# A change to a kernel

A Trainium2 kernel in Tile for eight cores. Each change is traced through the code before it is run; then its result is given, and at the end why.

## The inputs

From the reference program:

~~~python
kernel_name = 'mk_audio_tower_d1_tok_audfeat768_r4_e9f6dd'
~~~

The reference program's inputs, by name, type and shape, before any split over the cores:

~~~text
x: bfloat16 [8, 1024, 192]
L0_tok_w: bfloat16 [192, 1]
L0_tok_b: bfloat16 [1]
L0_attn_Wq: bfloat16 [4, 192, 192]
L0_attn_bq: bfloat16 [4, 192]
L0_attn_Wk: bfloat16 [4, 192, 192]
L0_attn_bk: bfloat16 [4, 192]
L0_attn_Wv: bfloat16 [4, 192, 192]
L0_attn_bv: bfloat16 [4, 192]
L0_attn_Wc: bfloat16 [4, 192, 192]
L0_attn_bc: bfloat16 [4, 192]
L0_attn_Wo: bfloat16 [4, 192, 192]
L0_attn_bo: bfloat16 [4, 192]
L0_attn_g1: bfloat16 [4, 192]
L0_attn_b1: bfloat16 [4, 192]
L0_attn_Wi: bfloat16 [4, 192, 768]
L0_attn_bi: bfloat16 [4, 768]
L0_attn_Wo2: bfloat16 [4, 768, 192]
L0_attn_bo2: bfloat16 [4, 192]
L0_attn_g2: bfloat16 [4, 192]
L0_attn_b2: bfloat16 [4, 192]
L0_ffn_enc_w: bfloat16 [192, 64]
L0_ffn_enc_b: bfloat16 [64]
L0_ffn_sw_w: bfloat16 [64, 8]
L0_ffn_sw_b: bfloat16 [8]
L0_ffn_w1: bfloat16 [8, 192, 64]
L0_ffn_b1: bfloat16 [8, 64]
L0_ffn_w2: bfloat16 [8, 64, 192]
L0_ffn_b2: bfloat16 [8, 192]
~~~

## The kernel

This version passes the check below.

~~~python
import math
from concourse import bass, mybir
import concourse.tile as tile
F32 = mybir.dt.float32
BF = mybir.dt.bfloat16
HF = mybir.dt.float16
I32 = mybir.dt.int32
AF = mybir.ActivationFunctionType
ALU = mybir.AluOpType
AX = mybir.AxisListType
L, H, D, DH, F = 4, 12, 192, 16, 768
NTOK, S = 1024, 717
NB = 6
HW = (384, 333)
QS = 384
ROWS = (128, 128, 128, 128, 128, 77)
SHIFT = 16.0
HP = 6
def input_shard_spec():
    return {"x": (("core_a", "core_b", "hbm"), None, None)}
class K:
    def __init__(self, tc, ins, outs):
        self.tc, self.nc, self.ins, self.outs = tc, tc.nc, ins, outs
    def mm(self, out, lhsT, rhs, start, stop):
        self.nc.tensor.matmul(out, lhsT=lhsT, rhs=rhs, start=start, stop=stop)
    def tr_(self, out, in_, ident):
        self.nc.tensor.transpose(out, in_, ident)
    def st(self, shape, dt, name):
        return self.cp.tile(shape, dt, name=name)
    def t_bank(self):
        return self.pp.tile([128, 512], F32, tag="t", bufs=2, name="t_ps")
    def s_bank(self):
        return self.pp.tile([128, 2, 512], F32, tag="s", bufs=2, name="s_ps")
    def tr_bank(self, dt):
        return self.pp.tile([128, 1024], dt, tag="tr", bufs=1, name="tr_ps")
    def dma(self, out, in_):
        if self.early:
            self.ndma += 1
            self.nc.sync.dma_start(out=out, in_=in_)
        else:
            self.nc.gpsimd.dma_start(out=out, in_=in_)
    def weight_tiles(self):
        w = {}
        for nm, shape in (("WA", [128, 2, D]), ("WB", [128, 2, D]), ("SA", [128, 2, D]), ("SB", [128, 2, D]),
                          ("PA", [128, 2, 3, 128]), ("PB", [128, 2, 3, 128]), ("WoA", [128, D]), ("WoB", [128, D]), ("RBo", [128, D]),
                          ("RBo2", [128, D]), ("WiA", [128, F]), ("WiB", [128, F]), ("W2", [128, 6, D])):
            w[nm] = self.st(shape, BF, "w" + nm)
        z = self.nc.gpsimd
        for nm in ("WB", "SB", "WoB", "RBo", "RBo2", "WiB"):
            z.memset(w[nm][0:64], 0.0)
        for nm in ("PA", "PB"):
            z.memset(w[nm][:], 0.0)
        for m, v in ((0, -4.0 * SHIFT), (1, 1.0)):
            z.memset(w["PB"][0:1, m].rearrange("p g (a d) -> p (g a) d", a=4)[:, :, 16:17], v)
        for nm in ("RBo", "RBo2"):
            z.memset(w[nm][64:128, 0:128], 0.0)
            self.nc.gpsimd.tensor_copy(w[nm][64:128, 128:192], self.idf[64:128, 64:128])
        self.w = w
    def load_proj(self, l):
        ins, dma, w = self.ins, self.dma, self.w
        for tA, tB, names in (("SA", "SB", "qk"), ("WA", "WB", "cv")):
            for m, nm in enumerate(names):
                a = ins["L0_attn_W" + nm]
                dma(w[tA][:, m], a[l, 0:128, :])
                dma(w[tB][64:128, m], a[l, 128:192, :])
                dma(w[tB][0:1, m], ins["L0_attn_b" + nm][l:l + 1, :])
        for src, dst in ((w["SA"], w["PA"]), (w["SB"], w["PB"])):
            for m in range(2):
                self.nc.gpsimd.tensor_copy(dst[:, m].rearrange("p g (a d) -> p (g a) d", a=4)[:, :, 0:DH],
                                           src[:, m].rearrange("p (h d) -> p h d", d=DH))
    def load_ffn(self, l):
        ins, dma, w = self.ins, self.dma, self.w
        dma(w["WoA"][:], ins["L0_attn_Wo"][l, 0:128, :])
        dma(w["WoB"][64:128], ins["L0_attn_Wo"][l, 128:192, :])
        dma(w["RBo"][0:1], ins["L0_attn_bo"][l:l + 1, :])
        dma(w["WiA"][:], ins["L0_attn_Wi"][l, 0:128, :])
        dma(w["WiB"][64:128], ins["L0_attn_Wi"][l, 128:192, :])
        dma(w["RBo2"][0:1], ins["L0_attn_bo2"][l:l + 1, :])
        dma(w["W2"][:], ins["L0_attn_Wo2"][l].rearrange("(k p) n -> p k n", p=128))
    def load(self):
        nc, ins = self.nc, self.ins
        st = self.st
        self.early, self.ndma, self.ahead = True, 0, 100
        ab = [t[:].rearrange("p r h c -> p (r h c)") for t in self.E1AB]
        gg = [t[:].rearrange("p r h c -> p (r h c)") for t in self.G]
        self.x_sb = ab[0].bitcast(BF)[:, 0:8 * D].rearrange("p (j d) -> p j d", j=8)
        self.oh = [ab[1 + j // 3].bitcast(BF)[:, (j % 3) * 768:(j % 3 + 1) * 768] for j in range(8)]
        self.sB = ab[4][:, 0:2048].bitcast(F32)
        self.sS = ab[5][:, 0:2048].bitcast(F32)
        self.jk = [gg[0][:, 0:1024], gg[1][:, 0:1024], gg[2][:, 0:1024], gg[3][:, 0:1024]]
        self.m2 = gg[0][:, 1024:2048].rearrange("p (a b) -> p a b", a=8)
        self.iota = gg[1].bitcast(HF)[:, 1024:1792]
        self.w_b = gg[2][:, 1024:1024 + D]
        xv = ins["x"][0].rearrange("(p j) d -> p j d", j=8)
        nc.sync.dma_start(out=self.x_sb[:, 0:4], in_=xv[:, 0:4])
        nc.scalar.dma_start(out=self.w_b, in_=ins["L0_tok_w"][:, 0].partition_broadcast(128))
        nc.sync.dma_start(out=self.x_sb[:, 4:8], in_=xv[:, 4:8])
        self.tokb = st([128, 1], BF, "tokb")
        nc.scalar.dma_start(out=self.tokb[:], in_=ins["L0_tok_b"][:].partition_broadcast(128))
        self.qM = st([128, 3, 4, QS], HF, "qM")
        self.cM = st([128, 3, 4, QS], BF, "cM")
        nc.vector.memset(self.qM[:], 0.0)
        self.idf = st([128, 128], F32, "idf")
        nc.gpsimd.memset(self.idf[:], 0.0)
        nc.gpsimd.affine_select(out=self.idf[:], in_=self.idf[:], pattern=[[-1, 128]], compare_op=ALU.not_equal,
                                fill=1.0, base=0, channel_multiplier=1)
        self.idh = st([128, 128], HF, "idh")
        self.idb = st([128, 128], BF, "idb")
        nc.gpsimd.tensor_copy(self.idh[:], self.idf[:])
        nc.gpsimd.tensor_copy(self.idb[:], self.idf[:])
        nc.gpsimd.memset(self.m2, 0.5)
        nc.gpsimd.affine_select(out=self.m2, in_=self.m2, pattern=[[0, 8], [-1, 128]], compare_op=ALU.is_gt,
                                fill=-0.5, base=0, channel_multiplier=1)
        self.m8 = st([128, 8, 8], F32, "m8")
        nc.gpsimd.memset(self.m8[:], 1.0)
        nc.gpsimd.affine_select(out=self.m8[:], in_=self.m8[:], pattern=[[1, 8], [-1, 8]], compare_op=ALU.is_gt,
                                fill=0.0, base=0, channel_multiplier=0)
        nc.gpsimd.iota(self.iota, pattern=[[1, 768]], base=0, channel_multiplier=0, allow_small_or_imprecise_dtypes=True)
        self.negI = st([128, 128], BF, "negI")
        nc.gpsimd.tensor_scalar(self.negI[:], self.idf[:], -1.0, None, op0=ALU.mult)
        self.ones1 = st([128, 1], F32, "ones1")
        nc.gpsimd.memset(self.ones1[:], 1.0)
        self.mhalf = st([128, 3], F32, "mhalf")
        nc.gpsimd.memset(self.mhalf[:], -0.5)
        self.iota8 = st([128, 3, 8], F32, "iota8")
        nc.gpsimd.iota(self.iota8[:], pattern=[[0, 3], [1, 8]], base=0, channel_multiplier=0, allow_small_or_imprecise_dtypes=True)
    def load2(self):
        nc, ins, st = self.nc, self.ins, self.st
        dma = self.dma
        nc.gpsimd.memset(self.cM[:], 0.0)
        self.weight_tiles()
        self.load_proj(0)
        self.load_ffn(0)
        z = nc.gpsimd
        self.RX = st([128, D], BF, "RX")
        z.memset(self.RX[:], 0.0)
        z.tensor_copy(self.RX[64:128, 128:192], self.idf[64:128, 64:128])
        pv = st([64, 128], BF, "pvrows")
        pw = st([32, 128], BF, "pwrows")
        nc.gpsimd.memset(pv[:], 0.0)
        nc.gpsimd.memset(pw[:], 0.0)
        dma(pv[0:24, :], ins["L0_attn_bi"][:, :].rearrange("l (k p) -> (l k) p", p=128))
        for i, nm in enumerate(("g1", "b1", "g2", "b2")):
            a = ins["L0_attn_" + nm]
            dma(pv[24 + 4 * i:28 + 4 * i, :], a[:, 0:128])
            dma(pw[4 * i:4 * i + 4, 64:128], a[:, 128:192])
        dma(pv[40:44, :], ins["L0_ffn_b1"][:, :].rearrange("(c e) r -> c (e r)", e=2))
        dma(pw[16:17, 0:64], ins["L0_ffn_enc_b"][:].unsqueeze(0))
        self.pvrows, self.pwrows = pv, pw
        self.encA = st([128, 64], BF, "encA")
        self.encB = st([128, 64], BF, "encB")
        z.memset(self.encB[0:64], 0.0)
        dma(self.encA[:], ins["L0_ffn_enc_w"][0:128, :])
        dma(self.encB[64:128], ins["L0_ffn_enc_w"][128:192, :])
        self.sw = st([65, 8], BF, "sw")
        dma(self.sw[0:64, :], ins["L0_ffn_sw_w"][:, :])
        dma(self.sw[64:65, :], ins["L0_ffn_sw_b"][:].unsqueeze(0))
        self.w1A = st([128, 8, 64], BF, "w1A")
        self.w1B = st([128, 8, 64], BF, "w1B")
        z.memset(self.w1B[0:64], 0.0)
        w1 = ins["L0_ffn_w1"]
        dma(self.w1A[:], w1[:, 0:128, :].rearrange("e d r -> d e r"))
        dma(self.w1B[64:128], w1[:, 128:192, :].rearrange("e d r -> d e r"))
        self.w2 = st([128, 4, D], BF, "w2")
        dma(self.w2[:], ins["L0_ffn_w2"][:, :, :].rearrange("(c e) r d -> (e r) c d", e=2))
        self.b2 = st([8, D], BF, "b2")
        dma(self.b2[:], ins["L0_ffn_b2"][:, :])
        z = nc.gpsimd
        self.xT = [(st([128, QS], HF, f"xTA{h}"), st([128, QS], HF, f"xTB{h}")) for h in range(2)]
        self.aT = [(st([128, QS], HF, "aTA"), st([128, QS], HF, "aTB"))] * 2
        self.cxT = [(st([128, QS], HF, "cxTA"), st([128, QS], HF, "cxTB"))] * 2
        self.hT = [st([128, 6, QS], HF, "hT")] * 2
        for A, B in (self.xT[0], self.xT[1], self.aT[0]):
            z.memset(A[:, 320:], 0.0)
            z.memset(B[:], 0.0)
            z.memset(B[0:1, :], 1.0)
        z.memset(self.cxT[0][0][:, 320:], 0.0)
        z.memset(self.cxT[0][1][:], 0.0)
        k1, c1, v1 = st([128, 3, QS], HF, "kTB"), st([128, 3, QS], BF, "cTB"), st([128, 3, H, 17], HF, "VB")
        self.kT = [[st([128, 3, QS], HF, f"kTA{p}"), k1] for p in range(2)]
        self.qT = [st([128, 3, QS], HF, f"qT{h}") for h in range(2)]
        z.memset(self.qT[1][:, :, 320:], 0.0)
        self.cT = [[st([128, 3, QS], BF, f"cTA{p}"), c1] for p in range(2)]
        self.V = [[st([128, 3, H, 17], HF, f"VA{p}"), v1] for p in range(2)]
        for p in range(2):
            for h in range(2 - p):
                z.memset(self.V[p][h][:, :, :, 16:17], 2.0)
                if h:
                    z.memset(self.kT[p][h][:, :, 320:], 0.0)
                    z.memset(self.cT[p][h][:, :, 320:], 0.0)
        self.cn = st([128, 3, H, 32], BF, "cn")
        z.memset(self.cn[:, :, :, 16:], 0.0)
        self.recs = st([128, L, 2, HP, 12], F32, "recs")
        self.h_nat = st([128, NB, D], BF, "h_nat")
        self.out_nat = st([128, NB, D], BF, "out_nat")
    def e_tiles(self):
        st = lambda sh, dt, nm: self.ep.tile(sh, dt, name=nm)
        z = self.nc.gpsimd
        self.E2AA = [st([128, 3, 2, QS], BF, f"E2AA{i}") for i in range(HP)]
        self.E1AA = [st([128, 2, 768], HF, f"E1AA{i}") for i in range(HP)]
        self.ET = [st([128, 12, 128], HF, f"ET{i}") for i in range(6)]
        self.E1AB = [st([128, 3, 2, QS], HF, f"E1AB{i}") for i in range(HP)]
        self.G = [st([128, 3, 2, QS], BF, f"G{i}") for i in range(4)]
        self.E2BA = self.E2AB = [self.G[0], self.G[2]]
        self.E2BB = [self.G[1], self.G[3]]
        self.E1BB = [st([128, 2, 768], HF, f"E1BB{i}") for i in range(2)]
        for t in self.E1BB:
            z.memset(t[:], 1.0)
    def pad_cols(self):
        for t in self.E1AB + self.G:
            self.nc.gpsimd.memset(t[:, :, :, 332:], 1.0)
    def e1tba(self, i):
        return self.G[2 * i + 1][:].bitcast(HF).rearrange("p r h (l k) -> p (r h l) k", l=3)
    def consts2(self):
        nc = self.nc
        self.sel = self.st([8, 512], BF, "sel")
        nc.gpsimd.memset(self.sel[:], 1.0)
        nc.gpsimd.affine_select(out=self.sel[:], in_=self.sel[:], pattern=[[1, 512]], compare_op=ALU.is_ge,
                                fill=0.0, base=0, channel_multiplier=-64)
        nc.gpsimd.affine_select(out=self.sel[:], in_=self.sel[:], pattern=[[-1, 512]], compare_op=ALU.is_ge,
                                fill=0.0, base=63, channel_multiplier=64)
        tr = self.tr_bank(BF)
        self.tr_(tr[:, 0:64], self.pvrows[:, :], self.idb[0:64, 0:64])
        self.tr_(tr[:, 64:96], self.pwrows[:, :], self.idb[0:32, 0:32])
        self.pc = self.st([128, 64], F32, "pc")
        self.pd = self.st([128, 32], F32, "pd")
        nc.vector.tensor_copy(self.pc[:], tr[:, 0:64])
        nc.vector.tensor_copy(self.pd[:], tr[:, 64:96])
    def select(self):
        nc, wp = self.nc, self.wp
        s = wp.tile([128, 8], F32, name="s", bufs=1)
        for j in range(8):
            nc.vector.scalar_tensor_tensor(self.jk[j % 4][:, 0:D], self.x_sb[:, j], 1.0, self.w_b, op0=ALU.mult, op1=ALU.mult,
                                           accum_out=s[:, j:j + 1])
        nc.vector.tensor_scalar(s[:], s[:], self.tokb[:], None, op0=ALU.add)
        sB = self.sB.rearrange("p (a b) -> p a b", a=8)
        nc.vector.tensor_copy(sB, s[:].unsqueeze(2).broadcast_to([128, 8, 128]))
        ns = wp.tile([128, 8], F32, name="ns", bufs=1)
        nc.vector.tensor_scalar(ns[:], s[:], -1.0, None, op0=ALU.mult)
        srow = self.s_bank()
        sr = srow[:].rearrange("p a b -> p (a b)")
        for j in range(8):
            self.tr_(sr[:, j * 128:(j + 1) * 128], sB[:, j], self.idf[:])
        sS = self.sS
        nc.vector.tensor_copy(sS, sr)
        SS = wp.tile([128, 8], F32, name="SS", bufs=1)
        TC = wp.tile([128, 8], F32, name="TC", bufs=1)
        for j in range(8):
            nc.scalar.activation(self.jk[j % 2], sr, AF.Sign, bias=ns[:, j:j + 1], accum_out=SS[:, j:j + 1])
            nc.vector.scalar_tensor_tensor(self.jk[2 + j % 2], sS, s[:, j:j + 1], self.m2.rearrange("p a b -> p (a b)"),
                                           op0=ALU.is_equal, op1=ALU.mult, accum_out=TC[:, j:j + 1])
        eq = wp.tile([128, 8, 8], F32, name="eq", bufs=1)
        nc.vector.tensor_tensor(eq[:], s[:].unsqueeze(2).broadcast_to([128, 8, 8]),
                                s[:].unsqueeze(1).broadcast_to([128, 8, 8]), op=ALU.is_equal)
        nc.vector.tensor_tensor(eq[:], eq[:], self.m8[:], op=ALU.mult)
        cr = wp.tile([128, 8], F32, name="cr", bufs=1)
        nc.vector.tensor_reduce(cr[:], eq[:], axis=AX.X, op=ALU.add)
        nc.vector.tensor_tensor(TC[:], TC[:], cr[:], op=ALU.add)
        rank = wp.tile([128, 8], F32, name="rank", bufs=1)
        nc.vector.tensor_scalar(SS[:], SS[:], 0.5, 512.0, op0=ALU.mult, op1=ALU.add)
        nc.vector.tensor_tensor(rank[:], SS[:], TC[:], op=ALU.add)
        for half in range(2):
            for j in range(8):
                hs = slice(half * QS, half * QS + QS)
                nc.vector.tensor_scalar(self.oh[j][:, hs], self.iota[:, hs], rank[:, j:j + 1], None, op0=ALU.is_equal)
    def pick(self, half):
        nc = self.nc
        ys = [self.t_bank(), self.t_bank()]
        for lb in range(3):
            y = ys[lb // 2][:, (lb % 2) * D:(lb % 2 + 1) * D]
            b = half * 3 + lb
            for j in range(8):
                self.mm(y, self.oh[j][:, b * 128:(b + 1) * 128], self.x_sb[:, j], j == 0, j == 7)
        hn = self.h_nat[:, half * 3:half * 3 + 3]
        nc.vector.tensor_copy(hn[:, 0:2], ys[0][:, 0:2 * D].rearrange("p (a d) -> p a d", a=2))
        nc.vector.tensor_copy(hn[:, 2], ys[1][:, 0:D])
        self.ln_T([hn[:, 0], hn[:, 1], hn[:, 2]], half, 1e-5, None, self.xT[half])
    def ln_T(self, ys, half, eps, gb, dst):
        nc, wp = self.nc, self.wp
        n = HW[half]
        st6 = wp.tile([128, 3, 6], F32, name="st6", bufs=2)
        mv = wp.tile([128, 3, 2], F32, name="mv", bufs=2)
        for lb in range(3):
            nc.vector.bn_stats(st6[:, lb], ys[lb])
        for lb in range(3):
            nc.vector.bn_aggr(mv[:, lb], st6[:, lb])
        rstd = wp.tile([128, 3], F32, name="rstd", bufs=2)
        nc.gpsimd.tensor_scalar(rstd[:], mv[:, :, 1], eps, None, op0=ALU.add)
        nc.gpsimd.tensor_tensor(rstd[:], rstd[:], self.mhalf[:], op=ALU.pow)
        z = wp.tile([128, 3, D], HF, name="z16", bufs=2)
        for lb in range(3):
            nc.vector.tensor_scalar(z[:, lb], ys[lb], mv[:, lb, 0:1], rstd[:, lb:lb + 1],
                                    op0=ALU.subtract, op1=ALU.mult)
        self.toT(z, half, gb, dst)
    def toT(self, z, half, gb, dst):
        nc = self.nc
        n = HW[half]
        tr = self.tr_bank(HF)
        for lb in range(3):
            nr = ROWS[half * 3 + lb]
            self.tr_(tr[:, lb * 128:lb * 128 + nr], z[0:nr, lb, 0:128], self.idh[0:nr, 0:nr])
            self.tr_(tr[:, 384 + lb * 128:384 + lb * 128 + nr], z[0:nr, lb, 64:192], self.idh[0:nr, 0:nr])
        if gb is None:
            nc.vector.tensor_copy(dst[0][:, 0:n], tr[:, 0:n])
            nc.vector.tensor_copy(dst[1][64:128, 0:n], tr[64:128, 384:384 + n])
        else:
            l, gi = gb
            a, b = 24 + 4 * gi + l, 28 + 4 * gi + l
            nc.vector.tensor_scalar(dst[0][:, 0:n], tr[:, 0:n], self.pc[:, a:a + 1], self.pc[:, b:b + 1],
                                    op0=ALU.mult, op1=ALU.add)
            a, b = 4 * gi + l, 4 * gi + 4 + l
            nc.vector.tensor_scalar(dst[1][64:128, 0:n], tr[64:128, 384:384 + n], self.pd[64:128, a:a + 1], self.pd[64:128, b:b + 1],
                                    op0=ALU.mult, op1=ALU.add)
    def qkvc(self, l, half):
        nc, wp, w = self.nc, self.wp, self.w
        p = l % 2
        n = HW[half]
        xA, xB = self.xT[half]
        cn, V = self.cn, self.V[p][half]
        craw = wp.tile([128, 3, D], BF, name="craw", bufs=1)
        sqc = wp.tile([128, 3, D], BF, name="sqc", bufs=1)
        nrm = wp.tile([128, 3, H], F32, name="nrm", bufs=2)
        hd = lambda a: a.rearrange("p (h d) -> p h d", d=DH)
        first = l == 0 and half == 0
        evac = nc.scalar.copy if first else nc.vector.tensor_copy
        def keys(m, dst):
            for g in range(3):
                t = self.t_bank()
                self.mm(t[:, 0:n], w["PA"][:, m, g], xA[:, 0:n], True, False)
                self.mm(t[:, 0:n], w["PB"][:, m, g], xB[:, 0:n], False, True)
                evac(dst[:, g, 0:n], t[:, 0:n])
        with self.tc.high_priority(offset=self.ahead):
            ts = [self.t_bank(), self.t_bank()]
            ys = [ts[lb // 2][:, (lb % 2) * D:(lb % 2 + 1) * D] for lb in range(3)]
            for lb in range(3):
                cs = slice(lb * 128, lb * 128 + 128)
                self.mm(ys[lb], xA[:, cs], w["WA"][:, 0], True, False)
                self.mm(ys[lb], xB[:, cs], w["WB"][:, 0], False, True)
                evac(craw[:, lb], ys[lb])
                nc.vector.tensor_tensor(sqc[:, lb], craw[:, lb], craw[:, lb], op=ALU.mult)
                nc.vector.tensor_reduce(nrm[:, lb], hd(sqc[:, lb]), axis=AX.X, op=ALU.add)
            nf = nrm[:].rearrange("p b h -> p (b h)")
            y = wp.tile([128, 36], F32, name="nwt", bufs=2)
            tt = wp.tile([128, 36], F32, name="tt", bufs=2)
            nc.vector.tensor_scalar(y[:].bitcast(I32), nf.bitcast(I32), -0.5, 1597463007.0, op0=ALU.mult, op1=ALU.add)
            for _ in range(2):
                nc.vector.scalar_tensor_tensor(tt[:], nf, -0.5, y[:], op0=ALU.mult, op1=ALU.mult)
                nc.vector.tensor_tensor(tt[:], tt[:], y[:], op=ALU.mult)
                nc.vector.scalar_tensor_tensor(y[:], tt[:], 1.5, y[:], op0=ALU.add, op1=ALU.mult)
            nc.vector.tensor_tensor(cn[:, :, :, 0:DH], craw[:].rearrange("p b (h d) -> p b h d", d=DH),
                                    y[:].rearrange("p (b h) -> p b h", h=H).unsqueeze(3).broadcast_to([128, 3, H, DH]),
                                    op=ALU.mult)
        yield
        keys(1, self.kT[p][half])
        yield
        self.transpose_c(l, half)
        yield
        keys(0, self.qT[half])
        yield
        ts = [self.t_bank(), self.t_bank()]
        ys = [ts[lb // 2][:, (lb % 2) * D:(lb % 2 + 1) * D] for lb in range(3)]
        for lb in range(3):
            cs = slice(lb * 128, lb * 128 + 128)
            self.mm(ys[lb], xA[:, cs], w["WA"][:, 1], True, False)
            self.mm(ys[lb], xB[:, cs], w["WB"][:, 1], False, True)
        nc.vector.tensor_copy(V[:, 0:2, :, 0:DH], ts[0][:, 0:2 * D].rearrange("p (b h d) -> p b h d", b=2, d=DH))
        nc.vector.tensor_copy(V[:, 2, :, 0:DH], hd(ts[1][:, 0:D]))
        yield
    def transpose_c(self, l, half):
        nc, n = self.nc, HW[half]
        for gs in ((0, 1), (2,)):
            tr = self.tr_bank(BF)
            for gi, g in enumerate(gs):
                for lb in range(3):
                    nr = ROWS[half * 3 + lb]
                    self.tr_(tr[:, gi * QS + lb * 128:gi * QS + lb * 128 + nr],
                             self.cn[0:nr, lb, 4 * g:4 * g + 4].rearrange("p h d -> p (h d)"), self.idb[0:nr, 0:nr])
            ng = len(gs)
            nc.vector.tensor_copy(self.cT[l % 2][half][:, gs[0]:gs[0] + ng, 0:n],
                                  tr[:, 0:ng * QS].rearrange("p (t q) -> p t q", t=ng)[:, :, 0:n])
    def masks(self, which, l, half):
        src = self.qT[half] if which == "q" else self.cT[l % 2][half]
        dst = self.qM if which == "q" else self.cM
        for g in range(3):
            for a in range(4):
                ps = slice(32 * a, 32 * a + 32)
                self.nc.vector.tensor_copy(dst[ps, g, a], src[ps, g])
    def hsl(self, hp, hh):
        return hp // 2, 2 * (hp % 2) + hh
    def smm(self, out, lhsT, rhs, start, stop):
        with self.tc.high_priority(offset=self.ahead):
            self.mm(out, lhsT, rhs, start, stop)
    def sc2(self, l, hp, kh, qh, dst):
        p, n = l % 2, HW[qh]
        for rl in range(3):
            s = self.s_bank()
            for hh in range(2):
                g, a = self.hsl(hp, hh)
                self.smm(s[:, hh, 0:n], self.kT[p][kh][:, g, rl * 128:rl * 128 + 128],
                        self.qM[:, g, a, 0:n], True, True)
            self.nc.scalar.activation(dst[:, rl, :, 0:n], s[:, :, 0:n], AF.Exp, scale=0.25)
            yield
    def sc1(self, l, hp, kh, qh, dst):
        p, n = l % 2, HW[qh]
        if kh != qh:
            for rl in range(3):
                s = self.s_bank()
                for hh in range(2):
                    g, a = self.hsl(hp, hh)
                    self.smm(s[:, hh, 0:n], self.cT[p][kh][:, g, rl * 128:rl * 128 + 128],
                            self.cM[:, g, a, 0:n], True, True)
                self.nc.scalar.activation(dst[:, rl, :, 0:n], s[:, :, 0:n], AF.Exp, scale=-1.0)
                yield
            return
        s = self.s_bank()
        for hh in range(2):
            g, a = self.hsl(hp, hh)
            self.smm(s[:, hh, 0:n], self.cT[p][kh][:, g, 0:128], self.cM[:, g, a, 0:n], True, True)
        self.nc.scalar.activation(dst[:, :, 0:n], s[:, :, 0:n], AF.Exp, scale=-1.0)
        yield
        s = self.s_bank()
        for hh in range(2):
            g, a = self.hsl(hp, hh)
            self.smm(s[:, hh, 0:256], self.cT[p][kh][:, g, 128:256], self.cM[:, g, a, 128:384], True, True)
            self.smm(s[:, hh, 256:n], self.cT[p][kh][:, g, 256:384], self.cM[:, g, a, 256:n], True, True)
        self.nc.scalar.activation(dst[:, :, QS:QS + n], s[:, :, 0:n], AF.Exp, scale=-1.0)
        yield
    def sym(self, src, dst, nblk):
        self.nc.sync.dma_start_transpose(out=dst, in_=src)
    def pv(self, l, hp, qh, m):
        nc, p = self.nc, l % 2
        i2 = hp % 2
        acc = self.accs[:, hp % 2]
        av = acc[:, 0:204].rearrange("p (m l h d) -> p m l h d", h=2, l=3, m=2)
        for lb in range(3):
            for hh in range(2):
                h = 2 * hp + hh
                cs = slice(lb * 128, lb * 128 + 128)
                ops = []
                for r in range(NB):
                    kh, rl = r // 3, r % 3
                    kr = ROWS[r]
                    late = 0
                    if m == 1:
                        e = ((self.E2AA[hp], self.E2AB[i2]), (self.E2BA[i2], self.E2BB[i2]))[kh][qh][0:kr, rl, hh, cs]
                    elif kh == qh:
                        if rl <= lb:
                            src = (self.E1AA[hp], self.E1BB[i2])[qh]
                            o = (0, 384, 640)[rl] + (lb - rl) * 128
                            e = src[0:kr, hh, o:o + 128]
                        else:
                            src = self.ET[hp if qh == 0 else 4 + i2]
                            e = src[0:kr, hh * 6 + {(1, 0): 1, (2, 0): 2, (2, 1): 4}[(rl, lb)]]
                            late = 1
                    elif kh == 0:
                        e = self.E1AB[hp][0:kr, rl, hh, cs]
                    else:
                        e = self.e1tba(i2)[0:kr, (lb * 2 + hh) * 3 + rl]
                        late = 2
                    ops.append((late, r, e, self.V[p][kh][0:kr, rl, h]))
                ops.sort(key=lambda o: o[:2])
                for i, (_, _, a, b) in enumerate(ops):
                    self.mm(av[:, m, lb, hh], a, b, i == 0, i == len(ops) - 1)
            yield
        if m:
            self.pvdone.add((l, hp, qh, m))
            return
        a0 = av[:, 0].rearrange("p l h d -> p l (h d)")
        nc.vector.scalar_tensor_tensor(a0, self.V[p][qh][:, :, 2 * hp:2 * hp + 2].rearrange("p l h d -> p l (h d)"),
                                       1.0 - math.exp(-1.0), a0, op0=ALU.mult, op1=ALU.add)
        af = acc[:, 0:204].rearrange("p (c d) -> p c d", d=17)
        rec = self.recs[:, l, qh, hp]
        nc.vector.reciprocal(rec, af[:, :, 16])
        cm = self.wp.tile([128, 2, 3, 2 * DH], F32, name="cm", bufs=2)
        nc.vector.tensor_tensor(cm[:].rearrange("p m l (h d) -> p (m l h) d", h=2), af[:, :, 0:DH],
                                rec.unsqueeze(2).broadcast_to([128, 12, DH]), op=ALU.mult)
        nc.vector.tensor_tensor(self.ctx[qh][:, :, 2 * hp * DH:(2 * hp + 2) * DH], cm[:, 0], cm[:, 1], op=ALU.add)
    def tail(self, l, half):
        nc, wp = self.nc, self.wp
        n = HW[half]
        cA, cB = self.cxT[half]
        self.toT(self.ctx[half], half, None, (cA, cB))
        yield
        xA, xB = self.xT[half]
        aA, aB = self.aT[half]
        ts = [self.t_bank(), self.t_bank()]
        ys = [ts[lb // 2][:, (lb % 2) * D:(lb % 2 + 1) * D] for lb in range(3)]
        for lb in range(3):
            cs = slice(lb * 128, lb * 128 + 128)
            self.mm(ys[lb], xB[:, cs], self.w["RBo"][:], True, False)
            self.mm(ys[lb][:, 0:128], xA[:, cs], self.idb[:], False, False)
            self.mm(ys[lb], cA[:, cs], self.w["WoA"][:], False, False)
            self.mm(ys[lb], cB[:, cs], self.w["WoB"][:], False, True)
        yield
        self.ln_T(ys, half, 1e-12, (l, 0), (aA, aB))
        yield from self.pad(14)
        hT = self.hT[half]
        for k in range(6):
            t = self.t_bank()
            self.mm(t[:, 0:n], self.w["WiA"][:, k * 128:k * 128 + 128], aA[:, 0:n], True, False)
            self.mm(t[:, 0:n], self.w["WiB"][:, k * 128:k * 128 + 128], aB[:, 0:n], False, True)
            nc.scalar.activation(hT[:, k, 0:n], t[:, 0:n], AF.Gelu, bias=self.pc[:, l * 6 + k:l * 6 + k + 1])
        yield
        ts = [self.t_bank(), self.t_bank()]
        ys = [ts[lb // 2][:, (lb % 2) * D:(lb % 2 + 1) * D] for lb in range(3)]
        for lb in range(3):
            cs = slice(lb * 128, lb * 128 + 128)
            self.mm(ys[lb], aB[:, cs], self.w["RBo2"][:], True, False)
            self.mm(ys[lb][:, 0:128], aA[:, cs], self.idb[:], False, False)
            for k in range(6):
                self.mm(ys[lb], hT[:, k, cs], self.w["W2"][:, k], False, k == 5)
        yield
        self.ln_T(ys, half, 1e-12, (l, 2), (xA, xB))
        yield
    def moe(self, half):
        nc, wp = self.nc, self.wp
        n = HW[half]
        xA, xB = self.xT[half]
        tA, tB = self.aT[half]
        ts = [self.t_bank(), self.t_bank()]
        ys = [ts[lb // 2][:, (lb % 2) * D:(lb % 2 + 1) * D] for lb in range(3)]
        for lb in range(3):
            cs = slice(lb * 128, lb * 128 + 128)
            self.mm(ys[lb], self.idb[:], self.h_nat[:, half * 3 + lb], True, False)
            self.mm(ys[lb][:, 0:128], xA[:, cs], self.idb[:], False, False)
            self.mm(ys[lb], xB[:, cs], self.RX[:], False, True)
        h2 = self.E2AA[half][:].rearrange("p a b c -> p (a b c)")[:, 0:6 * D].bitcast(F32).rearrange("p (a d) -> p a d", a=3)
        yield from self.pad(4)
        nc.scalar.activation(h2[:, 0:2].rearrange("p a d -> p (a d)"), ts[0][:, 0:2 * D], AF.Copy)
        nc.scalar.activation(h2[:, 2], ts[1][:, 0:D], AF.Copy)
        self.ln_T([h2[:, lb] for lb in range(3)], half, 1e-5, None, (tA, tB))
        yield from self.pad(4)
        t = self.t_bank()
        self.mm(t[0:64, 0:n], self.encA[:], tA[:, 0:n], True, False)
        self.mm(t[0:64, 0:n], self.encB[:], tB[:, 0:n], False, True)
        e1 = self.E1AA[2 + half][:].rearrange("p a b -> p (a b)")
        eT = e1[0:65, 0:QS]
        nc.gpsimd.memset(eT[64:65, :], 1.0)
        nc.gpsimd.memset(eT[0:64, 320:], 0.0)
        nc.vector.tensor_scalar(eT[0:64, 0:n], t[0:64, 0:n], self.pd[0:64, 16:17], None, op0=ALU.add)
        t = self.t_bank()
        for lb in range(3):
            self.mm(t[:, lb * 8:lb * 8 + 8], eT[:, lb * 128:lb * 128 + 128], self.sw[:], True, True)
        lg = wp.tile([128, 3, 8], F32, name="lg", bufs=2)
        nc.vector.tensor_copy(lg[:].rearrange("p a e -> p (a e)"), t[:, 0:24])
        mx = wp.tile([128, 3], F32, name="mx", bufs=2)
        nc.vector.tensor_reduce(mx[:], lg[:], axis=AX.X, op=ALU.max)
        df = wp.tile([128, 3, 8], F32, name="df", bufs=2)
        mxb = mx[:].unsqueeze(2).broadcast_to([128, 3, 8])
        nc.vector.tensor_tensor(df[:], lg[:], mxb, op=ALU.subtract)
        ex = wp.tile([128, 3, 8], F32, name="ex", bufs=2)
        yield from self.pad(6)
        nc.scalar.activation(ex[:].rearrange("p a e -> p (a e)"), df[:].rearrange("p a e -> p (a e)"), AF.Exp)
        sm = wp.tile([128, 3], F32, name="sm", bufs=2)
        nc.vector.tensor_reduce(sm[:], ex[:], axis=AX.X, op=ALU.add)
        nc.vector.reciprocal(sm[:], sm[:])
        ix = wp.tile([128, 3, 8], F32, name="ix", bufs=2)
        nc.vector.tensor_scalar(ix[:], df[:], 0.0, 100.0, op0=ALU.is_lt, op1=ALU.mult)
        nc.vector.tensor_tensor(ix[:], ix[:], self.iota8[:], op=ALU.add)
        mi = wp.tile([128, 3], F32, name="mi", bufs=2)
        nc.vector.tensor_reduce(mi[:], ix[:], axis=AX.X, op=ALU.min)
        nc.vector.tensor_tensor(ix[:], ix[:], mi[:].unsqueeze(2).broadcast_to([128, 3, 8]), op=ALU.is_equal)
        gt = wp.tile([128, 3, 8], HF, name="gt", bufs=2)
        nc.vector.tensor_tensor(gt[:], ix[:], sm[:].unsqueeze(2).broadcast_to([128, 3, 8]), op=ALU.mult)
        tr = self.tr_bank(HF)
        for lb in range(3):
            self.tr_(tr[0:8, lb * 128:lb * 128 + 128], gt[:, lb], self.idh[:])
        gT = e1[0:8, QS:2 * QS]
        nc.vector.tensor_copy(gT, tr[0:8, 0:QS])
        yield from self.pad(6)
        hg = self.E1AA[half][:].rearrange("p a (b c) -> p (a b) c", b=2)
        nc.gpsimd.memset(hg[:, :, 320:], 0.0)
        for c in range(4):
            t = self.t_bank()
            self.mm(t[:, 0:n], self.w1A[:, 2 * c:2 * c + 2].rearrange("p e r -> p (e r)"), tA[:, 0:n], True, False)
            self.mm(t[:, 0:n], self.w1B[:, 2 * c:2 * c + 2].rearrange("p e r -> p (e r)"), tB[:, 0:n], False, True)
            h1 = e1[:, (2 + c % 2) * QS:(3 + c % 2) * QS]
            nc.scalar.activation(h1[:, 0:n], t[:, 0:n], AF.Gelu, bias=self.pc[:, 40 + c:41 + c])
            t = self.t_bank()
            self.mm(t[:, 0:n], self.sel[:, c * 128:c * 128 + 128], gT[:, 0:n], True, True)
            nc.vector.tensor_tensor(hg[:, c, 0:n], h1[:, 0:n], t[:, 0:n], op=ALU.mult)
        ts = [self.t_bank(), self.t_bank()]
        ys = [ts[lb // 2][:, (lb % 2) * D:(lb % 2 + 1) * D] for lb in range(3)]
        for lb in range(3):
            cs = slice(lb * 128, lb * 128 + 128)
            self.mm(ys[lb], gT[:, cs], self.b2[:], True, False)
            for c in range(4):
                self.mm(ys[lb], hg[:, c, cs], self.w2[:, c], False, c == 3)
        yield
        on = self.out_nat[:, half * 3:half * 3 + 3]
        nc.vector.tensor_tensor(on[:, 0:2].rearrange("p a d -> p (a d)"), ts[0][:, 0:2 * D],
                                h2[:, 0:2].rearrange("p a d -> p (a d)"), op=ALU.add)
        nc.vector.tensor_tensor(on[:, 2], ts[1][:, 0:D], h2[:, 2], op=ALU.add)
    def run(self):
        tc = self.tc
        with tc.sbuf_pool(name="const", bufs=1) as self.cp, \
                tc.sbuf_pool(name="work", bufs=2) as self.wp, tc.psum_pool(name="psum", bufs=1) as self.pp:
            with tc.sbuf_pool(name="E", bufs=1) as self.ep:
                self.bg, self.pvq, self.ctx, self.pvdone = [], [], [None, None], set()
                with tc.manual_schedule(engines={mybir.EngineType.Activation}):
                    self.accs = self.pp.tile([128, 2, 256], F32, tag="pv", bufs=1, name="pv_ps")
                    self.e_tiles()
                    self.load()
                    self.select()
                    self.load2()
                    self.pick(0)
                    for _ in self.qkvc(0, 0):
                        pass
                    self.early = False
                    self.bg.append(self.second_half())
                    for l in range(L):
                        self.layer(l)
                    self.bg_flush()
                with tc.If(self.check()):
                    self.slow()
            self.gather()
    def check(self):
        nc, wp = self.nc, self.wp
        r = self.recs[:].rearrange("p l q h c -> p (l q h c)")
        n = L * 2 * HP * 12
        ge = self.E2AA[4][:].rearrange("p a b c -> p (a b c)")[:, 0:n]
        le = self.E2AA[5][:].rearrange("p a b c -> p (a b c)")[:, 0:n]
        cnt = wp.tile([128, 1], F32, name="cnt", bufs=1)
        nc.vector.tensor_scalar(ge, r, 1e-30, None, op0=ALU.is_ge)
        nc.vector.scalar_tensor_tensor(le, r, 1e20, ge, op0=ALU.is_le, op1=ALU.mult, accum_out=cnt[:])
        t = self.t_bank()
        self.mm(t[0:1, 0:1], cnt[:], self.ones1[:], True, True)
        flag = wp.tile([1, 1], I32, name="flag", bufs=1)
        nc.vector.tensor_scalar(flag[:], t[0:1, 0:1], float(128 * n), None, op0=ALU.is_lt)
        return nc.values_load(flag[0:1, 0:1], min_val=0, max_val=1) > 0
    def slow(self):
        nc, wp = self.nc, self.wp
        run = lambda g: [None for _ in g]
        for half in range(2):
            hn = self.h_nat[:, half * 3:half * 3 + 3]
            self.ln_T([hn[:, lb] for lb in range(3)], half, 1e-5, None, self.xT[half])
        for l in range(L):
            self.load_proj(l)
            self.load_ffn(l)
            for half in range(2):
                run(self.qkvc(l, half))
            for half in range(2):
                ctx = self.ctx[half] = wp.tile([128, 3, D], HF, name=f"ctx{half}", bufs=1)
                for lb in range(3):
                    for h in range(H):
                        for m in range(2):
                            self.slow_rows(l, half, lb, h, m, ctx)
                run(self.tail(l, half))
        for half in range(2):
            run(self.moe(half))
    def slow_rows(self, l, half, lb, h, m, ctx):
        nc, wp, p = self.nc, self.wp, l % 2
        g, ps = h // 4, slice(32 * (h % 4), 32 * (h % 4) + 32)
        nr = ROWS[half * 3 + lb]
        cs = slice(lb * 128, lb * 128 + nr)
        q = (self.cT[p][half], self.qT[half])[m]
        ks = (self.cT, self.kT)[m][p]
        s = self.s_bank()[:].rearrange("p a b -> p (a b)")[0:nr]
        diag = lb * 128 + half * QS
        for o, kh, a, b in ((0, 0, 0, 384), (384, 1, 0, 128), (512, 1, 128, 333)):
            eye = m == 0 and o <= diag < o + b - a
            self.mm(s[:, o:o + b - a], q[ps, g, cs], ks[kh][ps, g, a:b], True, not eye)
            if eye:
                self.mm(s[:, diag:diag + nr], self.negI[0:nr, 0:nr], self.idb[0:nr, 0:nr], False, True)
        sc = (-1.0, 0.25)[m]
        mx = wp.tile([128, 1], F32, name="smx", bufs=2)
        nc.vector.tensor_reduce(mx[0:nr], s[:, 0:S], axis=AX.X, op=(ALU.min, ALU.max)[m])
        nc.vector.tensor_scalar(mx[0:nr], mx[0:nr], -sc, None, op0=ALU.mult)
        i = (h * 2 + m) % 2
        e = self.E1AB[2 * m + i][:].rearrange("p a b c -> p (a b c)")[:, 0:768]
        nc.gpsimd.memset(e, 0.0)
        nc.scalar.activation(e[0:nr, 0:S], s[:, 0:S], AF.Exp, bias=mx[0:nr], scale=sc)
        et = self.G[2 * m + i][:].rearrange("p a b c -> p (a b c)").bitcast(HF)[:, 0:768].rearrange("p (b q) -> p b q", b=6)
        self.sym(e, et, 6)
        t = self.t_bank()
        for r in range(NB):
            kr = ROWS[r]
            self.mm(t[:, 0:17], et[0:kr, r], self.V[p][r // 3][0:kr, r % 3, h], r == 0, r == NB - 1)
        rc = wp.tile([128, 1], F32, name="src", bufs=2)
        nc.vector.reciprocal(rc[:], t[:, 16:17])
        o = ctx[:, lb, h * DH:(h + 1) * DH]
        if m == 0:
            nc.vector.tensor_scalar(o, t[:, 0:DH], rc[:], None, op0=ALU.mult)
        else:
            nc.vector.scalar_tensor_tensor(o, t[:, 0:DH], rc[:], o, op0=ALU.mult, op1=ALU.add)
    def second_half(self):
        self.consts2()
        yield
        self.pick(1)
        yield
        yield from self.qkvc(0, 1)
        self.pad_cols()
    def pad(self, n):
        for _ in range(n):
            yield
    def fill(self, gen):
        for _ in gen:
            self.pv_step(self.pvrate)
            self.bg_step()
    def pv_step(self, n=1):
        while self.pvq and n:
            try:
                next(self.pvq[0])
                n -= 1
            except StopIteration:
                self.pvq.pop(0)
    def pv_until(self, *key):
        while key not in self.pvdone:
            self.pv_step()
    def pv_flush(self):
        self.pv_step(10 ** 6)
    def bg_step(self):
        while self.bg:
            try:
                w = next(self.bg[0])
            except StopIteration:
                self.bg.pop(0)
                continue
            break
    def bg_flush(self):
        self.pv_flush()
        while self.bg:
            for _ in self.bg.pop(0):
                pass
    def post(self, l, half):
        while self.pvq:
            yield
        yield from self.tail(l, half)
        if l < L - 1:
            yield from self.qkvc(l + 1, half)
        else:
            yield from self.moe(half)
    def layer(self, l):
        self.masks("c", l, 0)
        self.masks("q", l, 0)
        self.pvrate = 3
        for hp in range(HP):
            self.fill(self.sc1(l, hp, 0, 0, self.E1AA[hp]))
            self.sym(self.E1AA[hp][:].rearrange("p h c -> p (h c)"), self.ET[hp][:], 12)
            self.fill(self.sc2(l, hp, 0, 0, self.E2AA[hp]))
        self.bg_flush()
        if l:
            self.load_ffn(l)
        if l < L - 1:
            self.load_proj(l + 1)
        self.masks("c", l, 1)
        self.pvrate = 1
        self.ctx[0] = self.wp.tile([128, 3, D], HF, name="ctx0", bufs=1)
        def ab(hp):
            i2 = hp % 2
            for rl, _ in enumerate(self.sc1(l, hp, 0, 1, self.E1AB[hp])):
                self.sym(self.E1AB[hp][:, rl].rearrange("p h c -> p (h c)"), self.e1tba(i2)[:, rl * 6:rl * 6 + 6], 6)
                self.pv_step(self.pvrate)
                self.bg_step()
        def ba(hp):
            self.fill(self.sc2(l, hp, 1, 0, self.E2BA[hp % 2]))
        ba(0)
        for hp in range(HP):
            self.pvq.append(self.pv(l, hp, 0, 1))
            if hp < HP - 1:
                ba(hp + 1)
            if hp:
                self.pvq.append(self.pv(l, hp - 1, 0, 0))
            self.pv_until(l, hp, 0, 1)
            ab(hp)
        self.pvq.append(self.pv(l, HP - 1, 0, 0))
        self.masks("q", l, 1)
        self.ctx[1] = self.wp.tile([128, 3, D], HF, name="ctx1", bufs=1)
        self.bg.append(self.post(l, 0))
        def bb(hp):
            i2 = hp % 2
            self.fill(self.sc1(l, hp, 1, 1, self.E1BB[i2]))
            self.sym(self.E1BB[i2][:].rearrange("p h c -> p (h c)"), self.ET[4 + i2][:], 12)
        bb(0)
        for hp in range(HP):
            self.fill(self.sc2(l, hp, 0, 1, self.E2AB[hp % 2]))
            self.fill(self.sc2(l, hp, 1, 1, self.E2BB[hp % 2]))
            self.pv_flush()
            if hp < HP - 1:
                bb(hp + 1)
            self.pvq += [self.pv(l, hp, 1, 1), self.pv(l, hp, 1, 0)]
        self.bg_flush()
        self.bg.append(self.post(l, 1))
    def gather(self):
        tc, nc = self.tc, self.nc
        gp = self.tc.sbuf_pool(name="gath", bufs=1)
        every = gp.__enter__().tile([128, 8, NB * D], BF, name="every")
        mine = self.out_nat
        with tc.collective(replica_groups=[list(range(8))], shared_outs=[every[:]], sems=1) as cc:
            (recv,) = cc.sems
            cc.remote_dma_broadcast_einops(every[:], mine[:].rearrange("p b d -> p (b d)"), remote_sem=recv,
                                           repeat="R p f -> S p R f")
            cc.wait_inc(recv, 16, acquire=[every[:]])
        out = self.outs[0]
        ev = every[:].rearrange("p r (b d) -> p r b d", b=NB)
        for r in range(8):
            eng = (nc.sync, nc.scalar, nc.gpsimd)[r % 3]
            eng.dma_start(out=out[r, 0:640, :].rearrange("(b p) d -> p b d", p=128), in_=ev[:, r, 0:5])
            eng.dma_start(out=out[r, 640:S, :], in_=ev[0:77, r, 5])
        gp.__exit__(None, None, None)
def kernel(tc, ins, outs):
    K(tc, ins, outs).run()
~~~

## The check

Each version is built for the chip and then run in the instruction-level simulator with its race detector on. The run must end, and the outputs must be finite and agree with the reference within bounds. A version can fail by a data race, a semaphore race, a deadlock, NaN or inf, wrong values, a read of memory that it has not written, or a refusal by the build. The simulator fills memory that was never written with NaN and refuses most reads of bytes that still belong to an earlier tile. Tile gives a tile its slot at its first write; tiles of one tag take their slots in the order in which the code first writes them, while other ready work may be reordered; a deadlock over slots is found when the kernel is built. The race detector takes semaphore waits and drains, with what follows from them, as order. Queue order serves between TensorE's matmuls and transposes, except in the row-tile case below; on another engine it does not order a compute instruction's write after an earlier compute instruction's read, whatever the distance. It also counts as data races, when nothing orders them, two engines on one PSUM bank and 32-partition quadrant, reads included; two matmuls from different row tiles of one tiling mode into one bank and quadrant; and two Pool instructions in which different Q7 cores both read or both write the same 16 partitions, the cores being counted from each operand's start partition. A wait on an engine's compute instruction covers its earlier compute instructions. Most reads of SBUF or PSUM bytes last written under another tensor's name are refused, padding included.

## Change 1, to the kernel above

~~~diff
--- before.py
+++ after.py
@@ -14,7 +14,7 @@
 HW = (384, 333)
 QS = 384
 ROWS = (128, 128, 128, 128, 128, 77)
-SHIFT = 16.0
+SHIFT = 32.0
 HP = 6
 def input_shard_spec():
     return {"x": (("core_a", "core_b", "hbm"), None, None)}
@@ -621,12 +621,12 @@
         ge = self.E2AA[4][:].rearrange("p a b c -> p (a b c)")[:, 0:n]
         le = self.E2AA[5][:].rearrange("p a b c -> p (a b c)")[:, 0:n]
         cnt = wp.tile([128, 1], F32, name="cnt", bufs=1)
-        nc.vector.tensor_scalar(ge, r, 1e-30, None, op0=ALU.is_ge)
-        nc.vector.scalar_tensor_tensor(le, r, 1e20, ge, op0=ALU.is_le, op1=ALU.mult, accum_out=cnt[:])
+        nc.vector.tensor_scalar(ge, r, 1e-33, None, op0=ALU.is_ge)
+        nc.vector.scalar_tensor_tensor(le, r, 1e30, ge, op0=ALU.is_le, op1=ALU.mult, accum_out=cnt[:])
         t = self.t_bank()
         self.mm(t[0:1, 0:1], cnt[:], self.ones1[:], True, True)
         flag = wp.tile([1, 1], I32, name="flag", bufs=1)
-        nc.vector.tensor_scalar(flag[:], t[0:1, 0:1], float(128 * n), None, op0=ALU.is_lt)
+        nc.vector.tensor_scalar(flag[:], t[0:1, 0:1], float(128 * n + 5), None, op0=ALU.is_lt)
         return nc.values_load(flag[0:1, 0:1], min_val=0, max_val=1) > 0
     def slow(self):
         nc, wp = self.nc, self.wp
@@ -641,6 +641,7 @@
                 run(self.qkvc(l, half))
             for half in range(2):
                 ctx = self.ctx[half] = wp.tile([128, 3, D], HF, name=f"ctx{half}", bufs=1)
+                nc.gpsimd.memset(ctx[:, 2], 0.0)
                 for lb in range(3):
                     for h in range(H):
                         for m in range(2):
@@ -677,12 +678,12 @@
             kr = ROWS[r]
             self.mm(t[:, 0:17], et[0:kr, r], self.V[p][r // 3][0:kr, r % 3, h], r == 0, r == NB - 1)
         rc = wp.tile([128, 1], F32, name="src", bufs=2)
-        nc.vector.reciprocal(rc[:], t[:, 16:17])
-        o = ctx[:, lb, h * DH:(h + 1) * DH]
+        nc.vector.reciprocal(rc[0:nr], t[0:nr, 16:17])
+        o = ctx[0:nr, lb, h * DH:(h + 1) * DH]
         if m == 0:
-            nc.vector.tensor_scalar(o, t[:, 0:DH], rc[:], None, op0=ALU.mult)
+            nc.vector.tensor_scalar(o, t[0:nr, 0:DH], rc[0:nr], None, op0=ALU.mult)
         else:
-            nc.vector.scalar_tensor_tensor(o, t[:, 0:DH], rc[:], o, op0=ALU.mult, op1=ALU.add)
+            nc.vector.scalar_tensor_tensor(o, t[0:nr, 0:DH], rc[0:nr], o, op0=ALU.mult, op1=ALU.add)
     def second_half(self):
         self.consts2()
         yield
~~~

### Trace

1. The diff, hunk by hunk.
 - `SHIFT` goes from 16 to 32. It is used only in `weight_tiles`, as `-4.0 * SHIFT` in column 16 of each head in `w["PB"][0:1, 0]`.
 - `check`: the bounds on `recs` become 1e-33 and 1e30, and the flag now compares with `128 * n + 5`.
 - `slow`: a Pool memset of `ctx[:, 2]` (tags ctx0/ctx1, fp16) is added.
 - `slow_rows`: `rc`, `o` and the reads of `t` are cut to `0:nr`.

2. Does the shift of 32 break the fast path? The q row 16 of each head becomes -128, exact in bf16 and fp16, and the k row 16 is 1.0. `scale=0.25` gives an offset of -32, so exponentials sit near 1.3e-14. Every `sc2` destination (`E2AA`, `G`) is bf16, which has fp32's exponent range. The offset is common to all keys, and `reciprocal` divides it out. With V column 16 at 2.0 and 717 keys, the reciprocal is near 5e10, finite in fp32. This part stays sound.

3. What does the flag become? n = 4·2·6·12 = 576, and 128·576 = 73728. `cnt` summed over partitions is at most 73728, while the threshold is 73733, exact in fp32. `is_lt` is therefore always true, the flag is 1, and `tc.If(self.check())` always enters `slow()`. The output now depends on the slow path, which must be traced in full.

4. State on entry. `h_nat` is written only in `pick`, and `moe` merely reads it, so `ln_T` from `hn` can rebuild `xT`. `ln_T` writes columns `0:n` of A and rows 64:128 of B. Row 0 of B keeps its 1.0, and A's columns from 333 in half 1 keep finite contents. Each layer calls `load_proj(l)` and `load_ffn(l)`, replacing the weights. The memset columns of `PB` survive because the copy touches only `0:DH`. `early` is False, so the DMAs go through Pool.

5. Keys and values. `qkvc(l, 0)` and `qkvc(l, 1)` both run before any `tail`, so both halves of kT, cT and V come from the layer's input. p = l % 2 selects first-half buffers; `k1`, `c1`, `v1` serve the second half. `V[...,16:17]` keeps 2.0.

6. `slow_rows`, first trip: half 0, lb 0, h 0, m 0; nr=128, ps 0:32. Score matmuls write columns 0:384 and 384:512 in bank 0 and 512:717 in bank 1; no output crosses a bank. diag=0, so the o=0 matmul is followed by `negI`·`idb` with start False. Could the later start at o=384 spoil that sum? By the Trainium skill's page on PSUM, it clears written-bits but not data, and the o=0 sum is already complete. Its data remains.

7. Middle trip: half 1, lb 0, h 5, m 1; ps 32:64. No eye; K=32 in row tile 32. Do row tiles collide? One `s` tile uses only one head's row tile plus the full-height eye, which is another tiling mode. The next use of that slot (`bufs=2`) follows the VectorE and ScalarE reads, hence a semaphore chain. Successive calls use different banks. No pair of row tiles of one mode in one bank is left unordered.

8. Last trip: half 1, lb 2, h 11, m 1; nr=77, diag 640. In the m=0 call just before, the eye covers 640:717, inside 512..717. Query columns are 256:333, all written by `qkvc`. `mx[0:nr]` is written and read on 77 rows. `nc.gpsimd.memset(e, 0.0)` covers all 128×768, so the transpose reads no unwritten bytes.

9. Transpose and sum. Since (h·2+m)%2 = m, m=0 uses `E1AB[0]`/`G[0]` and m=1 uses `E1AB[3]`/`G[3]`. `et` is [128,6,128]; block r holds keys r·128 onward, matching V block r%3 of half r//3, with kr=77 at r=5. The matmul into `t[:, 0:17]` writes all 128 rows. On the last block, rows 77:128 are sums of zeros.

10. Would a reciprocal of those zeros give inf? The line is now `nc.vector.reciprocal(rc[0:nr], t[0:nr, 16:17])`, which leaves them out. For live rows the maximum exponential is 1, so the denominator is about 2 or more. Every later use of `rc` is `rc[0:nr]`.

11. Is `ctx` fully defined? Rows `0:nr` of every lb and head are written with m=0 before m=1 adds. For half 1, lb 2, rows 77:128 hold zero from the memset; `toT` reads only `z[0:nr, lb, ...]`.

12. The added memset. It is the first write of ctx0/ctx1, so it takes the slot. The slot's former readers are the transposes of an earlier `tail`, all earlier in the code, so no cycle arises. It starts at partition 0, on Pool, in SBUF. Neighbouring Pool memsets of `e` hit other bytes; Tile orders the VectorE writes after it.

13. Values. For m=0 the bias is +min and scale -1. The diagonal score 1 less 1 gives weight exp(0), matching the fast path's added `1.0 - math.exp(-1.0)`. For m=1 the bias is -0.25·max, removing the shift. The factor 2 in V halves both terms, as in `pv`. The same function results.

14. `tail` and `moe` run as generators to the end. `moe` rewrites `out_nat` from `E1AA`/`E2AA`, which the slow rows do not touch; `check` used `E2AA[4]` and `[5]`, not those of `moe`. `gather` then reads `out_nat`.

15. Pools and operands. Tags `smx`, `src` and ctx exist in the old code at the same sizes. In the add, VectorE takes one PSUM tensor, and its SBUF operands start at partition 0.

16. Weighing. The change forces the slow path, so the riskiest places are the full-height eye beside the K=32 matmuls and the 77-row block. Step 7 closes the first by differing tiling modes, and `rc[0:nr]` with `z[0:nr, lb, ...]` closes the second. No fault is found; the forecast is a pass, with some doubt because the slow branch now decides the output.

Verdict before the run: it passes the check (chance of passing: 80 in 100).

### Result

The version passed the check.

## Why change 1 passed

A near version produced NaN or inf:

~~~text
concourse.bass_interp.WorkerFailure: Worker process crashed during simulation: 1 (exit code 1), 2 (exit code 1), 3 (exit code 1), 4 (exit code 1), 5 (exit code 1), 6 (exit code 1), 7 (exit code 1), 8 (exit code 1)
Worker 1 raised bass_rust.NonfiniteError: src_11169 has 51 nonfinite elements, 39.84375%
(The other workers' errors are in this exception's `raised`, and on stderr.)
~~~

From that version to this one:

~~~diff
--- before.py
+++ after.py
@@ -15,5 +15,5 @@
 QS = 384
 ROWS = (128, 128, 128, 128, 128, 77)
-SHIFT = 16.0
+SHIFT = 32.0
 HP = 6
 def input_shard_spec():
@@ -622,6 +622,6 @@
         le = self.E2AA[5][:].rearrange("p a b c -> p (a b c)")[:, 0:n]
         cnt = wp.tile([128, 1], F32, name="cnt", bufs=1)
-        nc.vector.tensor_scalar(ge, r, 1e-30, None, op0=ALU.is_ge)
-        nc.vector.scalar_tensor_tensor(le, r, 1e20, ge, op0=ALU.is_le, op1=ALU.mult, accum_out=cnt[:])
+        nc.vector.tensor_scalar(ge, r, 1e-33, None, op0=ALU.is_ge)
+        nc.vector.scalar_tensor_tensor(le, r, 1e30, ge, op0=ALU.is_le, op1=ALU.mult, accum_out=cnt[:])
         t = self.t_bank()
         self.mm(t[0:1, 0:1], cnt[:], self.ones1[:], True, True)
@@ -642,4 +642,5 @@
             for half in range(2):
                 ctx = self.ctx[half] = wp.tile([128, 3, D], HF, name=f"ctx{half}", bufs=1)
+                nc.gpsimd.memset(ctx[:, 2], 0.0)
                 for lb in range(3):
                     for h in range(H):
@@ -678,10 +679,10 @@
             self.mm(t[:, 0:17], et[0:kr, r], self.V[p][r // 3][0:kr, r % 3, h], r == 0, r == NB - 1)
         rc = wp.tile([128, 1], F32, name="src", bufs=2)
-        nc.vector.reciprocal(rc[:], t[:, 16:17])
-        o = ctx[:, lb, h * DH:(h + 1) * DH]
+        nc.vector.reciprocal(rc[0:nr], t[0:nr, 16:17])
+        o = ctx[0:nr, lb, h * DH:(h + 1) * DH]
         if m == 0:
-            nc.vector.tensor_scalar(o, t[:, 0:DH], rc[:], None, op0=ALU.mult)
+            nc.vector.tensor_scalar(o, t[0:nr, 0:DH], rc[0:nr], None, op0=ALU.mult)
         else:
-            nc.vector.scalar_tensor_tensor(o, t[:, 0:DH], rc[:], o, op0=ALU.mult, op1=ALU.add)
+            nc.vector.scalar_tensor_tensor(o, t[0:nr, 0:DH], rc[0:nr], o, op0=ALU.mult, op1=ALU.add)
     def second_half(self):
         self.consts2()
~~~

Where it could most easily have broken is the last query block of the second half in `slow_rows`, where nr = 77. The flag now compares with `128 * n + 5` = 73733, while the count is at most 73728, so `slow()` always runs.

For that block `e` is cleared on all 128 rows, but the exponential fills only `e[0:nr, 0:S]`. The matmul into `t[:, 0:17]` still writes 128 rows, and rows 77 to 127 are sums of zeros, so `t[:, 16:17]` is 0 there. `nc.vector.reciprocal(rc[0:nr], t[0:nr, 16:17])` leaves those rows out, and the later uses read `rc[0:nr]` only.

The near version had `nc.vector.reciprocal(rc[:], t[:, 16:17])`. Its message names `src_11169`, the tag of `rc`, with 51 nonfinite elements, 39.84375%: 128 − 77 = 51, and 51/128 is that share. The rule comes from the message and the code: a nonfinite element that a later VectorE instruction reads, as the near version read `rc[:]`, fails the run even in rows that `toT` never reads (`z[0:nr, ...]`).

In the original passing kernel the wide reciprocal also stood, inside `tc.If(self.check())`. There the threshold was `float(128 * n)`, so the branch is skipped when every reciprocal is within bounds.

On a chip. No chip run of this version is shown, and a pass in the simulator leaves that open.

The trace in hindsight. Steps 9 and 10 decided it: rows 77:128 of `t` are sums of zeros, and the narrowed reciprocal leaves them out; the near version's 51 elements confirm both. Step 3 established, from 73728 against 73733, that the slow path must run, and the near version's failure in the `src` tile shows it running. The result settles, for the simulator, the remaining doubt in step 16 that the slow branch decides the output. No step rested on left-out lines.

To carry over. When a change forces a seldom-taken branch to run, check each reciprocal there on the ragged last block, and the later uses that read it: rows beyond the valid count that hold zeros give inf, which the check refuses once a later VectorE instruction reads those rows, even where the later transposes leave them out.
